# A change to a kernel

A Trainium2 kernel in raw Bass. Each change is traced through the code before it is run; then its result is given, and at the end why.

## The inputs

From the reference program:

~~~python
kernel_name = 'mk_conv_seq_d2_conv_nhwc256_r2_77eefb'
~~~

The reference program's inputs, by name, type and shape:

~~~text
x: float32 [2, 128, 128, 128]
L0_conv_n1_g: float32 [128]
L0_conv_n1_b: float32 [128]
L0_conv_n2_g: float32 [128]
L0_conv_n2_b: float32 [128]
L0_conv_w1: float32 [2, 8, 16, 16]
L0_conv_b1: float32 [2, 8, 16]
L0_conv_w2: float32 [2, 8, 16, 16]
L0_conv_b2: float32 [2, 8, 16]
L0_conv_mw1: float32 [128, 512]
L0_conv_mb1: float32 [512]
L0_conv_mw2: float32 [512, 128]
L0_conv_mb2: float32 [128]
L1_conv_n1_g: float32 [128]
L1_conv_n1_b: float32 [128]
L1_conv_n2_g: float32 [128]
L1_conv_n2_b: float32 [128]
L1_conv_w1: float32 [2, 8, 16, 16]
L1_conv_b1: float32 [2, 8, 16]
L1_conv_w2: float32 [2, 8, 16, 16]
L1_conv_b2: float32 [2, 8, 16]
L1_conv_mw1: float32 [128, 512]
L1_conv_mb1: float32 [512]
L1_conv_mw2: float32 [512, 128]
L1_conv_mb2: float32 [128]
~~~

## The kernel

This version passes the check below. Parts that the changes do not touch are left out, as marked.

~~~python
from contextlib import ExitStack
import numpy as np
import concourse.bass as bass
from concourse import mybir
F32 = mybir.dt.float32
F32R = mybir.dt.float32r
I32 = mybir.dt.int32
ALU = mybir.AluOpType
ACT = mybir.ActivationFunctionType
P = 128
IMAGES, LAYERS = 2, 2
H = W = C = 128
HALF = C // 2
BLOCK = 16
BLOCKS = HALF // BLOCK
LATENT = 4 * C
CHUNKS = LATENT // P
KWS = W // 2
ROWS = 4
TILES = H // ROWS
TOK = ROWS * W
GROUP = 4
CGROUPS = C // GROUP
BATCHES = KWS // GROUP
UNITS = 2 * BATCHES + 2
# ... lines 26 to 29 left out
STEPS = [(layer, image) for layer in range(LAYERS) for image in range(IMAGES)]
LAG = 2
PAIRS = TILES // 2
RS = PAIRS + LAG
PRO_ACT = (7, 6, 6, 3)
CONSTS = 7 * P + 2 * BLOCKS
# ... lines 36 to 41 stand in the diff
SPEC_IN = 16 * 4
RAW_IN = MLP_IN = 16 * 2
X_CREDIT = 2
def row_of():
    h = np.arange(P)
    h[:HALF], h[HALF] = np.arange(1, HALF + 1), 0
    return h
def dft_constants():
# ... lines 50 to 52 left out
    scale = 1 / np.sqrt(P)
# ... lines 54 to 71 left out
class Chain:
    def __init__(self, eng, sem):
        self.eng, self.sem, self.base, self.trip, self.n = eng, sem, 0, None, 0
    def add(self, ins):
        ins.then_inc(self.sem, 1)
        self.n += 1
    def settle(self):
        at = self.base + self.n
        self.eng.wait_ge(self.sem, at if self.trip is None else self.trip * self.per + at)
# ... lines 81 to 85 left out
def afno(nc, x, consts, params, out):
    ctx = ExitStack()
    with ctx:
        top = [(nc.sbuf_base + 63) // 64 * 64]
        def at(name, shape, offset, dtype=F32):
            return nc.alloc_sbuf_tensor_at(name, shape, dtype, offset=offset)
        def size(shape):
            return int(np.prod(shape[1:])) * 4
        def sb(name, shape, dtype=F32):
            offset = top[0]
            top[0] = (offset + size(shape) + 31) // 32 * 32
# ... lines 97 to 111 stand in the diff
        w1s = sb("w1s", [P, 2, 2, 2, HALF])
        w2s = sb("w2s", [P, 2, 2, HALF])
        wraw = sb("wraw", [P, 2, 2, 2, BLOCK])
        vectors = sb("vectors", [P, 4, 2])
# ... lines 116 to 118 left out
        gain1 = sb("gain1", [P, C])
# ... lines 120 to 122 left out
        stats = sb("stats", [P, 2, 4 * ROWS, 3])
        rstd = sb("rstd", [P, 2, 4 * ROWS])
        var = sb("var", [P, 4 * ROWS])
        nt0 = sb("nt0", [P, 4 * ROWS])
        gz0 = sb("gz0", [P, ROWS, C])
        xout_at = top[0]
# ... lines 129 to 135 stand in the diff
        vsb = at("vsb", [P, 2, GROUP, 2, HALF], o); o += size(vsb.shape)
        csb = at("csb", [P, 2, GROUP, 2, HALF], o); o += size(csb.shape)
# ... lines 138 to 147 stand in the diff
        gel = at("gel", [P, 2, CHUNKS, TOK], o); o += size(gel.shape)
        mw1h = at("mw1h", [P, LATENT], o, F32R); o += size(mw1h.shape)
        mw1l = at("mw1l", [P, LATENT], o, F32R); o += size(mw1l.shape)
# ... lines 151 to 165 stand in the diff
        spec_built, dc_mm, spec_done = sem("spec_built"), sem("dc_mm"), sem("spec_done")
        st_pro, z_dve, z_act, gz_done, r_done, r_dve = (
            sem(n) for n in ("st_pro", "z_dve", "z_act", "gz_done", "r_done", "r_dve"))
        s1_mm, a_act, a_dve = (sem(n) for n in ("s1_mm", "a_act", "a_dve"))
        s2_mm, m1_mm, m2_mm = sem("s2_mm"), sem("m1_mm"), sem("m2_mm")
        g_out, e_out, u_out, o_out, v_out, y_done = (
            sem(n) for n in ("g_out", "e_out", "u_out", "o_out", "v_out", "y_done"))
        t_edge, x_mm = sem("t_edge"), sem("x_mm")
        ih_mm, v_act, v_dve = sem("ih_mm"), sem("v_act"), sem("v_dve")
        mlp_w, mlp_b_mm, mlp_b = sem("mlp_w"), sem("mlp_b_mm"), sem("mlp_b")
        iw_mm, h2_done, rs_done = sem("iw_mm"), sem("h2_done"), sem("rs_done")
        hn_done, t_mm, hi_out, lo_out = sem("hn_done"), sem("t_mm"), sem("hi_out"), sem("lo_out")
        f1_mm, gelu_out, f2_mm, x_out, mb2_done, z_new = (
            sem("f1_mm"), sem("gelu_out"), sem("f2_mm"), sem("x_out"), sem("mb2_done"), sem("z_new"))
# ... lines 180 to 185 stand in the diff
        def tile_of(j, r):
            t = 2 * j + r // 2
            return t * -1 + (TILES - 1) if r % 2 else t
        def rows(dram, h0, n):
            return dram[bass.ds(h0, n), :, :].rearrange("h w c -> w h c")
        def transfers(sp, dram, tile, j, r, done, row0, store):
            last = isinstance(j, int) and 4 * j + r == TILES - 1
            h0 = tile_of(j, r) * ROWS + (1 if r % 2 == 0 or last else 0)
# ... lines 194 to 196 left out
            for far, near, signal in whole:
                sp.dma_start(far if store else near, near if store else far).then_inc(signal, 16)
        block = ctx.enter_context(nc.Block())
        def inverse_std(dve, chain, m2, v, y, t):
# ... lines 201 to 203 left out
            for _ in range(3):
# ... lines 205 to 207 left out
                chain.add(dve.tensor_tensor(t, t, v, ALU.mult))
                chain.settle()
                chain.add(dve.scalar_tensor_tensor(y, t, 1.5, y, ALU.add, ALU.mult))
            chain.settle()
        def spectrum_of(n):
# ... lines 213 to 234 stand in the diff
                p = params[layer]
                sp.dma_start(wraw[:, :, :, :, :], p["blocks"]).then_inc(spec_in, 16)
                sp.dma_start(vectors[:, 0:3, :], p["vectors"]).then_inc(spec_in, 16)
                b2 = p["b2"].unsqueeze(0).to_broadcast([P, 2, 2, HALF])
                sp.dma_start(b2rep[:, :, :, :], b2).then_inc(spec_in, 16)
                sp.dma_start(betarow[0:1, :], p["n1_b"]).then_inc(spec_in, 16)
            def load_gain(layer):
                sp.dma_start(gain1[:, :], params[layer]["n1_g"].to_broadcast([P, C])).then_inc(gain_in, 16)
            def load_raw(layer):
                sp.dma_start(mw1raw[:, :], params[layer]["mw1"]).then_inc(raw_in, 16)
                sp.dma_start(columns[:, :], params[layer]["columns"]).then_inc(raw_in, 16)
            def load_mlp(layer):
                p = params[layer]
                sp.dma_start(mw2[:, :, :], p["mw2"].rearrange("(m k) c -> k m c", m=CHUNKS)).then_inc(mlp_in, 16)
# ... lines 249 to 269 stand in the diff
                    load_spectral(layer + 1)
                def load(j, r):
                    sp.wait_ge(r_done, R_POOL0 + TILES * s + 4 * j + r - 3)
                    transfers(sp, source[s + 1], xnext[:, r], j, r, xn_in[r], row0_in, False)
                def store(j, r):
                    sp.wait_ge(x_out, X_CREDIT + TILES * s + 4 * j + r + 1)
                    transfers(sp, target[s], xout[:, r % 2], j, r, x_st[r % 2], row0_st, True)
# ... lines 277 to 295 stand in the diff
        @block.tensor
        def _(pe):
            def dc_bias(n):
                pe.wait_ge(spec_built, n + 1)
                if n:
                    pe.wait_ge(h2_done, TILES * IMAGES * n)
                for q in range(2):
                    mm = pe.matmul(ps[:, 7, q:q + 1], w1s[0:HALF, 0, q].rearrange("p r c -> p (r c)"),
                                   beta64[0:HALF, q:q + 1], start=(q == 0), stop=True, skip_group_check=True)
                mm.then_inc(dc_mm, 1)
            def dft_w(s):
                if s:
                    pe.wait_ge(z_new, TILES * s)
                else:
                    pe.wait_ge(z_dve, Z_DVE0)
                    pe.wait_ge(z_act, sum(PRO_ACT))
                for cg in range(CGROUPS):
# ... lines 313 to 319 stand in the diff
                g, q = spectrum_of(n), n % 2
                b = g // 2
                if g >= 2:
# ... lines 323 to 329 stand in the diff
                g, q = spectrum_of(n), n % 2
                alone = n in (2, 3)
                if not alone:
                    pe.wait_ge(g_out, 2 * BATCHES * s + g + 1)
                if n >= 2:
                    pe.wait_ge(u_out, UNITS * s + n - 1)
# ... lines 336 to 340 left out
                even, odd = (w1s[:, i, q].rearrange("p r c -> p (r c)") for i in range(2))
                if alone:
                    dst = ps[:, 2 + q, 0:P].rearrange("p (j k) -> p j k", j=1)
                    mm = both(dst, nyq[HALF:P, q].rearrange("p (j k) -> p j k", j=1), odd[HALF:P], even[HALF:P], True)
                else:
                    dst = ps[:, 2 + q].rearrange("p (j k) -> p j k", j=GROUP)
                    src = gsb[:, q]
                    if g >= 2:
                        mm = both(dst, src, even, odd, True)
                    else:
                        both(dst[:, 1:], src[:, 1:], even, odd, True)
                        both(dst[:, 0:1], src[0:HALF, 0:1], even[0:HALF], odd[0:HALF], False)
                        mm = pe.matmul(ps[:, 2 + q, 0:1], IDENT, dcbias[:, q:q + 1], start=False, stop=True,
                                       skip_group_check=True)
                mm.then_inc(m1_mm, 1)
# ... lines 356 to 364 left out
            def filter_(s):
# ... lines 366 to 369 left out
                for a in (a_act, a_dve):
                    pe.wait_ge(a, CGROUPS // 2 * (s + 1))
                dft_h(s, 1)
                pe.wait_ge(spec_done, 1 + s // IMAGES)
# ... lines 374 to 382 left out
            def edges(s):
                pe.wait_ge(t_edge, s + 1)
                for i, m in enumerate((REVERSE, IDENT)):
                    mm = pe.matmul(ps[:, 6, 0:2 * C], m, tedge[:, i].rearrange("p k c -> p (k c)"),
                                   start=(i == 0), stop=(i == 1))
                mm.then_inc(x_mm, 1)
            def idft_h(s):
                pe.wait_ge(y_done, (UNITS + 1) * (s + 1) - 1)
                for cg in range(CGROUPS):
                    if cg == CGROUPS // 2:
                        pe.wait_ge(y_done, (UNITS + 1) * (s + 1))
                    if cg >= 4:
                        pe.wait_ge(v_dve if cg % 2 else v_act, CGROUPS // 2 * s + (cg - 4) // 2 + 1)
# ... lines 396 to 402 stand in the diff
                for m in range(CHUNKS):
                    mm = pe.matmul(ps[:, 5, m:m + 1], mw1raw[:, P * m:P * m + P], beta2[:, 0:1],
                                   start=(m == 0), stop=(m == CHUNKS - 1), skip_group_check=True)
# ... lines 406 to 413 stand in the diff
                    pe.matmul(dst[:, :, 1:], DO, odd[:, :, 1:], start=True, stop=True, skip_group_check=True)
                    mm = pe.matmul(dst[:, :, 0], DE, odd[:, :, 0], start=False, stop=True, skip_group_check=True)
                else:
                    mm = pe.matmul(ps[:, 7], DO, odd, start=True, stop=True)
                mm.then_inc(iw_mm, 1)
            def turn(s, n, r):
# ... lines 420 to 422 left out
                for i in range(ROWS):
                    mm = pe.transpose(ps[:, 4 + r % 2, P * i:P * i + P], hn[:, r % 2, i, :], IDENT)
                mm.then_inc(t_mm, 1)
# ... lines 426 to 435 left out
            def fc2(s, n, r, m):
                pe.wait_ge(gelu_out, CHUNKS * TILES * s + CHUNKS * n + m + 1)
                if m == 0:
                    pe.wait_ge(x_out, X_CREDIT + TILES * s + n - 1)
                for i in range(ROWS):
                    mm = pe.matmul(ps[:, r % 2, P * i:P * i + P], gel[:, r % 2, m, P * i:P * i + P], mw2[:, m, :],
                                   start=(m == 0 and i == 0), stop=(m == CHUNKS - 1), skip_group_check=True)
                if m == CHUNKS - 1:
                    mm.then_inc(f2_mm, 1)
            def mlp(s):
                pe.wait_ge(h2_done, TILES * s)
                for half in range(2):
                    for v in (v_act, v_dve):
                        pe.wait_ge(v, CGROUPS // 2 * s + CGROUPS // 4 * (half + 1))
# ... lines 450 to 456 stand in the diff
                idft_w(s, 1)
                turn(s, 0, 0)
# ... lines 459 to 465 left out
                def tile(j, r):
                    n = 4 * j + r
                    known = n if isinstance(j, int) else 4
# ... lines 469 to 488 left out
                mlp(s)
        @block.scalar
# ... lines 491 to 497 stand in the diff
                    act.copy(nyq[HALF:P, q], ps[HALF:P, q, 0:P])
                else:
                    act.wait_ge(m1_mm, UNITS * s + n - 1)
                act.copy(gsb[:, q].rearrange("p j k -> p (j k)"), ps[:, q]).then_inc(g_out, 1)
            def e_copy(s, n, q, kws=GROUP):
                act.wait_ge(m1_mm, UNITS * s + n + 1)
                src = ps[:, 2 + q].rearrange("p (j k) -> p j k", j=GROUP)
                act.copy(usb[:, q, 0:kws, 0:EVEN], src[:, 0:kws, 0:EVEN]).then_inc(e_out, 1)
            def o_relu(s, n, q, kws=GROUP, first=False):
                act.wait_ge(u_out, UNITS * s + n + 1)
                if not first:
                    act.wait_ge(m2_mm, UNITS * s + n - 1)
                dst = osb[:, q, 0:kws, :].rearrange("p j k -> p (j k)")
                src = usb[:, q, 0:kws, :].rearrange("p j k -> p (j k)")
# ... lines 512 to 518 stand in the diff
                    act.wait_ge(rs_done, RS * s + 2 * j + r // 2 + 1)
# ... lines 520 to 526 stand in the diff
                if part:
                    ins.then_inc(hn_done, 1)
            def hi(s, n, r):
                act.wait_ge(t_mm, TILES * s + n + 1)
                act.copy(hth[:, r % 2, :], ps[:, 4 + r % 2]).then_inc(hi_out, 1)
            def gelu(s, n, r, m):
# ... lines 533 to 535 left out
                act.activation(gel[:, r % 2, m, :], ps[:, 2 + m % 2], ACT.Gelu, bias=mb1f[:, m:m + 1]).then_inc(
# ... lines 537 to 539 left out
            for b in range(TILES // PB):
                act.wait_ge(st_pro, b + 1)
# ... lines 542 to 559 stand in the diff
                    e_copy(s, q, q)
                    o_relu(s, q, q, first=True)
# ... lines 562 to 578 left out
                act.wait_ge(y_done, (UNITS + 1) * (s + 1))
# ... lines 580 to 613 left out
        def _(dve):
# ... lines 615 to 641 left out
            def bn(buf, row, to):
                for i in range(ROWS - 2, -1, -2):
                    src = buf[:, bass.ds(row + i, 2), :].rearrange("p h c -> p c h")
                    ins = dve.bn_stats(to[:, i:i + 2, :].rearrange("p h k -> p (h k)"), src)
                return ins
            dve.wait_ge(mask_in, 16)
            dve.nop().then_inc(x_out, X_CREDIT)
            build_spectral(0)
            for b in range(TILES // PB):
                dve.wait_ge(x_in[b], 16)
                if b == TILES // PB // 2:
                    dve.wait_ge(row0_in, 16)
                h0 = PB * ROWS * b
# ... lines 655 to 661 stand in the diff
                                                 ALU.mult, ALU.mult))
                own.settle()
                dve.nop().then_inc(st_pro, 1)
# ... lines 665 to 676 stand in the diff
                    dve.wait_ge(z_dve, Z_DVE0)
                    dve.wait_ge(z_act, sum(PRO_ACT))
# ... lines 679 to 687 stand in the diff
                u = usb[:, q, 0:kws, :]
                ops = (ALU.add, ALU.subtract) if kws > 1 else (ALU.subtract, ALU.add)
                dve.tensor_tensor(u[:, :, EVEN:], u[:, :, 1:KWS], odd, ops[1])
                ins = dve.tensor_tensor(u[:, :, 1:KWS], u[:, :, 1:KWS], odd, ops[0])
                ins.then_inc(u_out, 1)
            def shrink(s, n, b, q, kws=GROUP):
                dve.wait_ge(m2_mm, UNITS * s + n + 1)
                bias = b2rep[:, q].rearrange("p r c -> p (r c)").unsqueeze(1).to_broadcast([P, kws, P])
                v = vsb[:, q].rearrange("p j r c -> p j (r c)")[:, 0:kws]
                cl = csb[:, q].rearrange("p j r c -> p j (r c)")[:, 0:kws]
                src = ps[:, 4 + q, 0:P * kws].rearrange("p (j k) -> p j k", j=kws)
                dve.tensor_tensor(v, src, bias, ALU.add).then_inc(v_out, 1)
                dve.wait_ge(v_out, UNITS * s + n + 1)
                own.add(dve.tensor_scalar(cl, v, -LAM, LAM, ALU.max, ALU.min))
                own.settle()
                v, cl = vsb[:, q], csb[:, q]
                if kws == 1 or isinstance(b, int) and b == 0:
                    edge = yedge[:, 0 if kws > 1 else 1, :, :, q]
                    ins = dve.tensor_tensor(edge, v[:, 0], cl[:, 0], ALU.subtract)
                    if kws == 1:
# ... lines 708 to 716 stand in the diff
                dve.wait_ge(y_done, (UNITS + 1) * s + 4)
                own.settle()
                shift = yedge[0:1, 0, 0].rearrange("p c q -> p q c")
                own.add(dve.tensor_tensor(shift, shift, betarow[0:1, :].rearrange("p (q c) -> p q c", q=2), ALU.add))
                own.settle()
                for i, op in enumerate((ALU.add, ALU.subtract)):
                    ins = dve.tensor_tensor(tedge[:, i], yedge[:, :, 0].rearrange("p k c q -> p k (c q)"),
                                            yedge[:, :, 1].rearrange("p k c q -> p k (c q)"), op)
# ... lines 725 to 735 stand in the diff
                own.settle()
                dve.scalar_tensor_tensor(mw1l[:, :], mw1raw[:, :], gain2[:, 0:1], mw1h[:, :].bitcast(F32),
                                         ALU.mult, ALU.subtract).then_inc(mlp_w, 1)
            def shift_bias(s):
                dve.wait_ge(mlp_b_mm, s + 1)
                dve.tensor_tensor(mb1f[:, :], ps[:, 5, 0:CHUNKS], mb1[:, :], ALU.add).then_inc(mlp_b, 1)
# ... lines 742 to 748 stand in the diff
                if last:
                    dve.tensor_tensor(low[:, 0:1], odd[:, 0:1], low[:, 0:1], ALU.add)
                    own.add(dve.tensor_tensor(low[:, 1:], even[:, 2::-1], low[:, 1:], ALU.add))
                    own.settle()
                    dve.tensor_tensor(top[:, 0:3], odd[:, :0:-1], top[:, 0:3], ALU.add)
                    ins = dve.tensor_tensor(low[:, 1:], low[:, 1:], odd[:, 1:], ALU.subtract)
                else:
# ... lines 756 to 758 left out
                    ins = dve.tensor_tensor(low, low, odd, ALU.subtract)
                ins.then_inc(h2_done, 2)
# ... lines 761 to 764 left out
            def x_new(s, i, r):
                n = 4 * i + r
                known = n if isinstance(i, int) else 4
                dve.wait_ge(f2_mm, TILES * s + n + 1)
                dve.wait_ge(mb2_done, TILES * s + n + 1)
                if not (s == 0 and known < 2):
# ... lines 771 to 794 stand in the diff
                            for r in (1, 3):
                                a_out(s, q, j, r)
                            residual(R_POOL0 + q * CGROUPS // 8 + j)
                    else:
                        with dve.Fori(0, CGROUPS // 8) as j:
# ... lines 800 to 823 left out
                dve.wait_ge(y_done, (UNITS + 1) * (s + 1))
# ... lines 825 to 827 left out
                def pair(i, h):
                    q = 2 * i + h
                    known = q if isinstance(i, int) else 4
                    main = known < PAIRS
# ... lines 832 to 836 left out
                    if 1 <= known <= PAIRS:
                        lower(s, 2 * q - 2, (2 * h - 2) % 4)
                    if known >= 3:
                        x_new(s, i + (2 * h - 5) // 4, (2 * h - 5) % 4)
# ... lines 841 to 847 stand in the diff
                        for e in range(2):
                            dve.wait_ge(xn_in[2 * h + e], 16 * (TILES // 4 * s + i))
                            if isinstance(i, int) and 2 * (q - LAG) + e == TILES - 1:
                                dve.wait_ge(row0_in, 16 * (s + 2))
                            rows_ = slice((2 + e) * ROWS, (3 + e) * ROWS)
                            ins = bn(xnext[:, 2 * h + e], 0, stats[:, h, rows_, :])
                    if main or nxt:
                        own.add(ins)
                        own.settle()
                        a, b = 0 if main else 2 * ROWS, 4 * ROWS if nxt else 2 * ROWS
                        inverse_std(dve, own, stats[:, h, a:b, 2], var[:, a:b], rstd[:, h, a:b], nt0[:, a:b])
                        dve.scalar_tensor_tensor(shift[:, h, a:b], stats[:, h, a:b, 1], -1.0, rstd[:, h, a:b],
                                                 ALU.mult, ALU.mult).then_inc(rs_done, 1)
                    if 1 <= known <= PAIRS:
# ... lines 862 to 873 stand in the diff
                        pair(i, h)
                own.leave(PAIRS // 2 - 1)
                for q in range(PAIRS - 2, PAIRS + LAG):
# ... lines 877 to 889 stand in the diff
                who = 0 if t % PB < PB - PRO_ACT[t // PB] else 1
                done[who] += 1
                pool.wait_ge((z_dve, z_act)[who], done[who])
# ... lines 893 to 901 stand in the diff
                    pool.wait_ge(gain_in, 16 * 2)
                pool.wait_ge(mlp_in, MLP_IN * (s + 1))
                def z_rows(j, r):
# ... lines 905 to 922 stand in the diff
                        h0 = ROWS * tile_of(j - 1, r)
# ... lines 924 to 945 stand in the diff
def kernel(**inputs):
    import numpy as _np
# ... lines 948 to 952 left out
    def given(name, a):
        a = _np.ascontiguousarray(a)
        arrays[f"in_{name}_dram"] = a
        return nc.dram_tensor(f"in_{name}_dram", a.shape, _mybir.dt.from_np(a.dtype), kind="ExternalInput").ap()
    def laid_out(layer):
# ... lines 958 to 960 left out
        def by_row(w):
            return w.reshape(2, 2, HALF, BLOCK).transpose(2, 0, 1, 3)
# ... lines 963 to 981 left out
~~~

## The check

Each version is built for the chip and then run in the instruction-level simulator with its race detector on. The run must end, and the outputs must be finite and agree with the reference within bounds. A version can fail by a data race, a semaphore race, a deadlock, NaN or inf, wrong values, a read of memory that it has not written, or a refusal by the build. The simulator fills memory that was never written with NaN and refuses most reads of bytes that still belong to an earlier tile.

## Change 1, to the kernel above

~~~diff
--- before.py
+++ after.py
@@ -36,6 +36,7 @@
 EVEN = KWS + 1
 PB = 8
 R_DVE = 8
+EARLY = 13
 R_POOL0 = TILES - R_DVE
 LAST = H // 2
 Z_DVE0 = TILES - sum(PRO_ACT)
@@ -97,15 +98,28 @@
             return at(name, shape, offset, dtype)
         def sem(name):
             return ctx.enter_context(nc.semaphore(name))
-        resid = sb("resid", [P, H, C])
-        zbuf_at = top[0]
-        zbuf = sb("zbuf", [P, H, C])
-        spec_at = top[0]
-        spec = sb("spec", [P, KWS, 2, 2, HALF])
-        spec_end = top[0]
-        yspec = spec[:, :, :, :, :].rearrange("p k a b d -> p (k a b d)").rearrange(
-            "p (k c q) -> p k c q", c=HALF, q=2)
-        zc = zbuf[:, :, :].rearrange("p h c -> p (h c)").rearrange("p (t h e) -> p t h e", h=H, e=2)
+        work_at = top[0]
+        first = sb("first", [P, H, C])
+        work_end = top[0]
+        arena_at = [0, 0]
+        arena = [None, None]
+        for i in range(2):
+            arena_at[i] = top[0]
+            arena[i] = sb(f"arena{i}", [P, H, C])
+        flat = [a[:, :, :].rearrange("p h c -> p (h c)") for a in arena]
+        paired = [a.rearrange("p (t h e) -> p t h e", h=H, e=2) for a in flat]
+        spectra = [a.rearrange("p (k a b d) -> p k a b d", a=2, b=2, d=HALF) for a in flat]
+        columns_of = [a.rearrange("p (q c k) -> p q c k", q=2, c=HALF) for a in flat]
+        def rows_of(s):
+            return paired[s % 2]
+        def spec_of(s):
+            return spectra[(s + 1) % 2]
+        def y_of(s):
+            return columns_of[s % 2]
+        def v_of(s):
+            return paired[(s + 1) % 2]
+        def resid_of(s):
+            return arena[s % 2]
         cst = sb("cst", [P, CONSTS])
         FW, FH, IH, DE, DO, IDENT, REVERSE = (cst[:, i * P:(i + 1) * P] for i in range(7))
         mask = cst[:, 7 * P:].rearrange("p (s b) -> p s b", s=2)
@@ -129,7 +143,7 @@
         xout = sb("xout", [P, 2, ROWS, C])
         assert top[0] <= nc.sbuf_usable_end, (top[0], nc.sbuf_usable_end)
         mw1raw = at("mw1raw", [P, LATENT], xout_at + size([P, ROWS, C]))
-        o = zbuf_at
+        o = work_at
         gsb = at("gsb", [P, 2, GROUP, P], o); o += size(gsb.shape)
         usb = at("usb", [P, 2, GROUP, P], o); o += size(usb.shape)
         osb = at("osb", [P, 2, GROUP, P], o); o += size(osb.shape)
@@ -138,10 +152,10 @@
         nyq = at("nyq", [P, 2, P], o); o += size(nyq.shape)
         yedge = at("yedge", [P, 2, 2, HALF, 2], o); o += size(yedge.shape)
         tedge = at("tedge", [P, 2, 2, C], o); o += size(tedge.shape)
-        assert o <= spec_at
-        o = spec_at
+        assert o <= work_at + EARLY * size([P, ROWS, C])
+        o = work_at
         xnext = at("xnext", [P, 4, ROWS, C], o); o += size(xnext.shape)
-        gz = at("gz", [P, 2, ROWS, C], o); o += size(gz.shape)
+        gz = at("gz", [P, 4, ROWS, C], o); o += size(gz.shape)
         hn = at("hn", [P, 2, ROWS, C], o); o += size(hn.shape)
         hth = at("hth", [P, 2, TOK], o, F32R); o += size(hth.shape)
         htl = at("htl", [P, 2, TOK], o, F32R); o += size(htl.shape)
@@ -151,15 +165,16 @@
         mw2 = at("mw2", [P, CHUNKS, C], o); o += size(mw2.shape)
         mb2rep = at("mb2rep", [P, C], o); o += size(mb2rep.shape)
         shift = at("shift", [P, 2, 4 * ROWS], o); o += size(shift.shape)
-        assert o <= spec_end
+        assert o <= work_end
+        o = arena_at[1]
         pst = at("pst", [P, TILES * ROWS, 3], o); o += size(pst.shape)
         prs = at("prs", [P, TILES * ROWS], o); o += size(prs.shape)
         pnm = at("pnm", [P, TILES * ROWS], o); o += size(pnm.shape)
         pva = at("pva", [P, PB * ROWS], o); o += size(pva.shape)
         pn0 = at("pn0", [P, PB * ROWS], o); o += size(pn0.shape)
-        assert o <= spec_end
         ps = ctx.enter_context(nc.psum_tensor("ps", [P, 8, 512], F32))
         between = nc.dram_tensor("between", [IMAGES, H, W, C], F32).ap()
+        aside = nc.dram_tensor("aside", [IMAGES, TILES, W, ROWS, C], F32).ap()
         cst_in, mask_in = sem("cst_in"), sem("mask_in")
         x_in = [sem(f"x_in{b}") for b in range(TILES // PB)]
         spec_in, gain_in, raw_in, mlp_in = sem("spec_in"), sem("gain_in"), sem("raw_in"), sem("mlp_in")
@@ -180,6 +195,9 @@
         xn_in = [sem(f"xn_in{i}") for i in range(4)]
         x_st = [sem(f"x_st{i}") for i in range(2)]
         row0_in, row0_st = sem("row0_in"), sem("row0_st")
+        early_st, late_st = sem("early_st"), sem("late_st")
+        gz_st = [sem(f"gz_st{i}") for i in range(4)]
+        resid_in = [sem(f"resid_in{i}") for i in range(3)]
         dve_own = sem("dve_own")
         source = [x[0], x[1], between[0], between[1]]
         target = [between[0], between[1], out[0], out[1]]
@@ -213,22 +231,23 @@
             return n if isinstance(n, int) and n < 2 else n - 2
         def place(c):
             return c % HALF, c // HALF
-        def evict_a(copy, q, cg, r):
-            dst = spec[:, :, q, :, bass.ds(GROUP * cg, GROUP)]
+        def evict_a(copy, s, q, cg, r):
+            dst = spec_of(s)[:, :, q, :, bass.ds(GROUP * cg, GROUP)]
             return copy(dst, ps[:, 2 + r].rearrange("p (i k r) -> p k r i", i=GROUP, r=2))
         def pairs(row):
             return row.rearrange("p (t e) -> p t e", e=2)
-        def zrow(h):
-            return zc[:, :, bass.ds(h, 1), :].rearrange("p t h e -> p t (h e)")
+        def zrow(s, h):
+            return rows_of(s)[:, :, bass.ds(h, 1), :].rearrange("p t h e -> p t (h e)")
+        RESID_IN = (16 * 4, 16 * 4, 16 * (TILES - 8))
         def by_row(tile):
             return tile.rearrange("p h (t e) -> p h t e", e=2)
-        def ztile(h0):
-            return zc[:, :, bass.ds(h0, ROWS), :].rearrange("p t h e -> p h t e")
+        def ztile(s, h0):
+            return rows_of(s)[:, :, bass.ds(h0, ROWS), :].rearrange("p t h e -> p h t e")
         def gains(g):
             return pairs(g).unsqueeze(1).to_broadcast([P, ROWS, C // 2, 2])
-        def evict_v(copy, cg, r):
+        def evict_v(copy, s, cg, r):
             n = GROUP // 2
-            return copy(zc[:, bass.ds(n * cg, n), :, :], ps[:, r].rearrange("p (t e h) -> p t h e", t=n, e=2))
+            return copy(v_of(s)[:, bass.ds(n * cg, n), :, :], ps[:, r].rearrange("p (t e h) -> p t h e", t=n, e=2))
         @block.sync
         def _(sp):
             def load_spectral(layer):
@@ -249,21 +268,38 @@
                 sp.dma_start(mb2rep[:, :], p["mb2"].to_broadcast([P, C])).then_inc(mlp_in, 16)
             n = PB * ROWS
             load_spectral(0)
-            sp.dma_start(resid[:, 0:n, :], rows(source[0], 1, n)).then_inc(x_in[0], 16)
+            sp.dma_start(first[:, 0:n, :], rows(source[0], 1, n)).then_inc(x_in[0], 16)
             load_gain(0)
-            sp.dma_start(resid[:, n:2 * n, :], rows(source[0], n + 1, n)).then_inc(x_in[1], 16)
-            sp.dma_start(resid[:, HALF, :], source[0][0]).then_inc(row0_in, 16)
-            sp.dma_start(resid[:, HALF + 1:3 * n, :], rows(source[0], HALF + 1, n - 1)).then_inc(x_in[2], 16)
-            sp.dma_start(resid[:, 3 * n:, :], rows(source[0], 3 * n, n)).then_inc(x_in[3], 16)
+            sp.dma_start(first[:, n:2 * n, :], rows(source[0], n + 1, n)).then_inc(x_in[1], 16)
+            sp.dma_start(first[:, HALF, :], source[0][0]).then_inc(row0_in, 16)
+            sp.dma_start(first[:, HALF + 1:3 * n, :], rows(source[0], HALF + 1, n - 1)).then_inc(x_in[2], 16)
+            sp.dma_start(first[:, 3 * n:, :], rows(source[0], 3 * n, n)).then_inc(x_in[3], 16)
+            def slot_of(t):
+                return 2 * t if t < TILES // 2 else 2 * (TILES - 1 - t) + 1
+            for t in range(TILES):
+                if t < R_POOL0:
+                    sp.wait_ge(r_done, t + 1)
+                else:
+                    sp.wait_ge(r_dve, t - R_POOL0 + 1)
+                sp.dma_start(aside[0, slot_of(t)], first[:, ROWS * t:ROWS * t + ROWS, :]).then_inc(
+                    early_st if t < EARLY else late_st, 16)
+            def put_aside(s, j, r):
+                sp.wait_ge(r_done, R_POOL0 + TILES * s + 4 * j + r + 1)
+                to = aside[(s + 1) % 2, bass.ds(4 * j + r, 1)].rearrange("t w h c -> w (t h) c")
+                sp.dma_start(to, gz[:, r]).then_inc(gz_st[r], 16)
             for s, (layer, _) in enumerate(STEPS):
                 last = s == len(STEPS) - 1
-                sp.wait_ge(r_done, R_POOL0 + TILES * s)
                 if s:
                     for i in range(2):
                         sp.wait_ge(x_st[i], 16 * (TILES // 2) * s)
                     sp.wait_ge(row0_st, 16 * s)
+                    for r in range(4):
+                        sp.wait_ge(gz_st[r], 16 * (TILES // 4) * s)
+                else:
+                    sp.wait_ge(early_st, 16 * EARLY)
+                    sp.wait_ge(late_st, 16 * (TILES - EARLY))
                 load_raw(layer)
-                sp.wait_ge(ih_mm, CGROUPS * (s + 1))
+                sp.wait_ge(y_done, (UNITS + 1) * (s + 1))
                 load_mlp(layer)
                 if not last and STEPS[s + 1][0] != layer:
                     load_gain(layer + 1)
@@ -277,19 +313,29 @@
                 if not last:
                     for r in range(4):
                         load(0, r)
+                for n in range(TILES):
+                    sp.wait_ge(ih_mm, CGROUPS * s + n + 1)
+                    sp.dma_start(resid_of(s)[:, ROWS * n:ROWS * n + ROWS, :], aside[s % 2, n]).then_inc(
+                        resid_in[min(n // 4, 2)], 16)
+                if not last:
                     with sp.Fori(1, TILES // 4 - 1) as j:
                         for r in range(4):
                             store(j - 1, r)
                             load(j, r)
+                            put_aside(s, j - 1, r)
                     for r in range(4):
                         store(TILES // 4 - 2, r)
                         load(TILES // 4 - 1, r)
+                        put_aside(s, TILES // 4 - 2, r)
+                    for r in range(4):
+                        store(TILES // 4 - 1, r)
+                        put_aside(s, TILES // 4 - 1, r)
                 else:
                     with sp.Fori(0, TILES // 4 - 1) as j:
                         for r in range(4):
                             store(j, r)
-                for r in range(4):
-                    store(TILES // 4 - 1, r)
+                    for r in range(4):
+                        store(TILES // 4 - 1, r)
             for i in range(2):
                 sp.wait_ge(x_st[i], 16 * (TILES // 2) * len(STEPS))
             sp.wait_ge(row0_st, 16 * len(STEPS))
@@ -313,7 +359,7 @@
                     if cg >= 4:
                         pe.wait_ge(a_dve if cg % 2 else a_act, CGROUPS // 2 * s + (cg - 4) // 2 + 1)
                     for i in range(GROUP):
-                        mm = pe.matmul(ps[:, 2 + cg % 4, P * i:P * i + P], zc[:, (GROUP * cg + i) // 2, :, i % 2], FW,
+                        mm = pe.matmul(ps[:, 2 + cg % 4, P * i:P * i + P], rows_of(s)[:, (GROUP * cg + i) // 2, :, i % 2], FW,
                                        start=True, stop=True)
                     mm.then_inc(s1_mm, 1)
             def dft_h(s, n):
@@ -323,7 +369,7 @@
                     pe.wait_ge(g_out, 2 * BATCHES * s + g - 1)
                 for i in range(GROUP):
                     mm = pe.matmul(ps[:, q, P * i:P * i + P],
-                                   spec[:, GROUP * b + i, q].rearrange("p r c -> p (r c)"), FH,
+                                   spec_of(s)[:, GROUP * b + i, q].rearrange("p r c -> p (r c)"), FH,
                                    start=True, stop=True)
                 mm.then_inc(s2_mm, 1)
             def mix1(s, n):
@@ -396,7 +442,7 @@
                     for i in range(GROUP):
                         ch, q = place(GROUP * cg + i)
                         mm = pe.matmul(ps[:, cg % 4, P * i:P * i + P],
-                                       yspec[:, :, ch, q], IH, start=True, stop=True)
+                                       y_of(s)[:, q, ch, :], IH, start=True, stop=True)
                     mm.then_inc(ih_mm, 1)
             def mlp_bias(s):
                 pe.wait_ge(raw_in, RAW_IN * (s + 1))
@@ -406,8 +452,8 @@
                 mm.then_inc(mlp_b_mm, 1)
             def idft_w(s, p):
                 pe.wait_ge(h2_done, TILES * s + 2 * p)
-                even = zc[:, :, bass.ds(p * ROWS, ROWS), :]
-                odd = zc[:, :, bass.ds(p * -ROWS + (H - ROWS), ROWS), :]
+                even = v_of(s)[:, :, bass.ds(p * ROWS, ROWS), :]
+                odd = v_of(s)[:, :, bass.ds(p * -ROWS + (H - ROWS), ROWS), :]
                 pe.matmul(ps[:, 6], DE, even, start=True, stop=True)
                 if isinstance(p, int) and p == PAIRS - 1:
                     dst = ps[:, 7].rearrange("p (t h e) -> p t h e", h=ROWS, e=2)
@@ -450,7 +496,7 @@
                     t = slice(HALF // 2 * half, HALF // 2 * half + HALF // 2)
                     for bank, m, h0 in ((6, DE, 0), (7, DO, H - ROWS)):
                         dst = ps[:, bank, TOK // 2 * half:TOK // 2 * half + TOK // 2]
-                        mm = pe.matmul(dst, m, zc[:, t, h0:h0 + ROWS, :], start=(half == 0), stop=True,
+                        mm = pe.matmul(dst, m, v_of(s)[:, t, h0:h0 + ROWS, :], start=(half == 0), stop=True,
                                        skip_group_check=True)
                 mm.then_inc(iw_mm, 1)
                 mlp_bias(s)
@@ -491,7 +537,7 @@
         def _(act):
             def a_out(s, q, j, r):
                 act.wait_ge(s1_mm, CGROUPS * s + CGROUPS // 2 * q + 4 * j + r + 1)
-                evict_a(act.copy, q, 4 * j + r, r).then_inc(a_act, 1)
+                evict_a(act.copy, s, q, 4 * j + r, r).then_inc(a_act, 1)
             def g_copy(s, n, q, first=False):
                 act.wait_ge(s2_mm, 2 * BATCHES * s + spectrum_of(n) + 1)
                 if first:
@@ -512,7 +558,7 @@
                 act.activation(dst, src, ACT.Relu, bias=b1v[:, q:q + 1]).then_inc(o_out, 1)
             def v_out_(s, cg, r):
                 act.wait_ge(ih_mm, CGROUPS * s + cg + 1)
-                evict_v(act.copy, cg, r).then_inc(v_act, 1)
+                evict_v(act.copy, s, cg, r).then_inc(v_act, 1)
             def normal(s, j, r, part):
                 n = 4 * j + r
                 if part == 0:
@@ -520,7 +566,7 @@
                     if not (isinstance(j, int) and n < 2):
                         act.wait_ge(t_mm, TILES * s + n - 1)
                 for i in (2 * part, 2 * part + 1):
-                    row = resid[:, bass.ds(ROWS * tile_of(j, r) + i, 1), :].rearrange("p h c -> p (h c)")
+                    row = resid_of(s)[:, bass.ds(ROWS * n + i, 1), :].rearrange("p h c -> p (h c)")
                     ins = act.activation(hn[:, r % 2, i, :], row, ACT.Identity,
                                          bias=shift[:, r // 2, r % 2 * ROWS + i:r % 2 * ROWS + i + 1],
                                          scale=rstd[:, r // 2, r % 2 * ROWS + i:r % 2 * ROWS + i + 1])
@@ -542,18 +588,23 @@
                 for t in range(PB - PRO_ACT[b], PB):
                     for i in range(ROWS):
                         h = (PB * b + t) * ROWS + i
-                        ins = act.activation(zrow(h), pairs(resid[:, h, :]), ACT.Identity,
+                        ins = act.activation(zrow(0, h), pairs(first[:, h, :]), ACT.Identity,
                                              bias=pnm[:, h:h + 1], scale=prs[:, h:h + 1])
                     ins.then_inc(z_act, 1)
             for s in range(len(STEPS)):
                 if s:
-                    act.wait_ge(r_done, R_POOL0 + TILES * s)
+                    act.wait_ge(x_out, X_CREDIT + TILES * s)
                 for q in range(2):
                     with act.Fori(0, CGROUPS // 8) as j:
                         for r in (0, 2):
                             a_out(s, q, j, r)
-                act.wait_ge(r_done, R_POOL0 + TILES * s)
-                act.wait_ge(r_dve, R_DVE)
+                if s:
+                    for r in range(4):
+                        act.wait_ge(gz_st[r], 16 * (TILES // 4) * s)
+                else:
+                    act.wait_ge(r_done, R_POOL0)
+                    act.wait_ge(r_dve, R_DVE)
+                    act.wait_ge(early_st, 16 * EARLY)
                 for q in range(2):
                     g_copy(s, q, q, first=True)
                 for q in range(2):
@@ -655,7 +706,7 @@
                 own_rows = slice(h0, h0 + PB * ROWS)
                 for t in range(PB):
                     h = h0 + ROWS * t
-                    own.add(bn(resid, h, pst[:, h:h + ROWS, :]))
+                    own.add(bn(first, h, pst[:, h:h + ROWS, :]))
                 own.settle()
                 inverse_std(dve, own, pst[:, own_rows, 2], pva[:, :], prs[:, own_rows], pn0[:, :])
                 own.add(dve.scalar_tensor_tensor(pnm[:, own_rows], pst[:, own_rows, 1], -1.0, prs[:, own_rows],
@@ -665,12 +716,12 @@
                 for t in range(PB - PRO_ACT[b]):
                     for i in range(ROWS):
                         h = h0 + ROWS * t + i
-                        ins = dve.tensor_scalar(zrow(h), pairs(resid[:, h, :]), pst[:, h, 1:2], prs[:, h:h + 1],
+                        ins = dve.tensor_scalar(zrow(0, h), pairs(first[:, h, :]), pst[:, h, 1:2], prs[:, h:h + 1],
                                                 ALU.subtract, ALU.mult)
                     ins.then_inc(z_dve, 1)
             def a_out(s, q, j, r):
                 dve.wait_ge(s1_mm, CGROUPS * s + CGROUPS // 2 * q + 4 * j + r + 1)
-                evict_a(dve.tensor_copy, q, 4 * j + r, r).then_inc(a_dve, 1)
+                evict_a(dve.tensor_copy, s, q, 4 * j + r, r).then_inc(a_dve, 1)
             def residual(t):
                 if t == R_POOL0:
                     dve.wait_ge(gain_in, 16)
@@ -679,9 +730,9 @@
                 else:
                     dve.wait_ge(r_dve, t - R_POOL0)
                 h = slice(ROWS * t, ROWS * t + ROWS)
-                own.add(dve.tensor_tensor(by_row(gz0[:, :, :]), ztile(ROWS * t), gains(gain1[:, :]), ALU.mult))
+                own.add(dve.tensor_tensor(by_row(gz0[:, :, :]), ztile(0, ROWS * t), gains(gain1[:, :]), ALU.mult))
                 own.settle()
-                dve.tensor_tensor(resid[:, h, :], resid[:, h, :], gz0[:, :, :], ALU.add).then_inc(r_dve, 1)
+                dve.tensor_tensor(first[:, h, :], first[:, h, :], gz0[:, :, :], ALU.add).then_inc(r_dve, 1)
             def combine(s, n, q, kws=GROUP):
                 dve.wait_ge(e_out, UNITS * s + n + 1)
                 odd = ps[:, 2 + q].rearrange("p (j k) -> p j k", j=GROUP)[:, 0:kws, EVEN:]
@@ -708,9 +759,10 @@
                         ins.then_inc(y_done, 1)
                         return
                     own.add(ins)
-                    dst, v, cl = yspec[:, 2:2 * GROUP, :, q], v[:, 1:], cl[:, 1:]
+                    dst, v, cl = y_of(s)[:, q, :, 2:2 * GROUP], v[:, 1:], cl[:, 1:]
                 else:
-                    dst = yspec[:, bass.ds(2 * GROUP * b, 2 * GROUP), :, q]
+                    dst = y_of(s)[:, q, :, bass.ds(2 * GROUP * b, 2 * GROUP)]
+                dst = dst.rearrange("p c k -> p k c")
                 v, cl = (t.rearrange("p j r c -> p (j r) c") for t in (v, cl))
                 dve.tensor_tensor(dst, v, cl, ALU.subtract).then_inc(y_done, 1)
             def edges(s):
@@ -725,11 +777,14 @@
                 ins.then_inc(t_edge, 1)
             def edges_out(s):
                 dve.wait_ge(x_mm, s + 1)
-                dve.tensor_scalar(yspec[:, 0:2].rearrange("p r c q -> p (r c q)"), ps[:, 6, 0:2 * C], 0.5, None,
-                                  ALU.mult).then_inc(y_done, 1)
+                dst = y_of(s)[:, :, :, 0:2].rearrange("p q c r -> p r q c")
+                src = ps[:, 6, 0:2 * C].rearrange("p (r c q) -> p r q c", r=2, q=2)
+                for r in range(2):
+                    ins = dve.tensor_scalar(dst[:, r], src[:, r], 0.5, None, ALU.mult)
+                ins.then_inc(y_done, 1)
             def v_out_(s, cg, r):
                 dve.wait_ge(ih_mm, CGROUPS * s + cg + 1)
-                evict_v(dve.tensor_copy, cg, r).then_inc(v_dve, 1)
+                evict_v(dve.tensor_copy, s, cg, r).then_inc(v_dve, 1)
             def split_weights(s):
                 dve.wait_ge(raw_in, RAW_IN * (s + 1))
                 own.add(dve.tensor_scalar(mw1h[:, :], mw1raw[:, :], gain2[:, 0:1], None, ALU.mult))
@@ -742,7 +797,7 @@
             def h2(s, i, h):
                 dve.wait_ge(iw_mm, PAIRS * s + 2 * i + h + 1)
                 last = isinstance(i, int) and 2 * i + h == PAIRS - 1
-                top, low = (by_row(resid[:, bass.ds(ROWS * tile_of(i, 2 * h + e), ROWS), :]) for e in range(2))
+                top, low = (by_row(resid_of(s)[:, bass.ds(ROWS * (4 * i + 2 * h + e), ROWS), :]) for e in range(2))
                 even = ps[:, 6].rearrange("p (t h e) -> p h t e", h=ROWS, e=2)
                 odd = ps[:, 7].rearrange("p (t h e) -> p h t e", h=ROWS, e=2)
                 own.add(dve.tensor_tensor(top, even, top, ALU.add))
@@ -771,24 +826,17 @@
                     dve.wait_ge(x_st[r % 2], 16 * (TILES // 2 * s) + (n - r % 2) * 8)
                 if s and known == 1:
                     dve.wait_ge(row0_st, 16 * s)
-                t = resid[:, bass.ds(ROWS * tile_of(i, r), ROWS), :].rearrange("p h c -> p (h c)")
+                t = resid_of(s)[:, bass.ds(ROWS * n, ROWS), :].rearrange("p h c -> p (h c)")
                 dve.tensor_tensor(xout[:, r % 2].rearrange("p h c -> p (h c)"), ps[:, r % 2], t, ALU.add).then_inc(
                     x_out, 1)
-            def last_tile(s, last):
+            def last_tile(s):
                 dve.wait_ge(f2_mm, TILES * (s + 1))
                 dve.wait_ge(mb2_done, TILES * (s + 1))
                 dve.wait_ge(x_st[1], 16 * (TILES // 2 * (s + 1) - 1))
-                t = resid[:, LAST:LAST + ROWS, :].rearrange("p h c -> p (h c)")
+                t = resid_of(s)[:, ROWS * (TILES - 1):, :].rearrange("p h c -> p (h c)")
                 dve.tensor_tensor(xout[:, 1].rearrange("p h c -> p (h c)"), ps[:, 1], t, ALU.add).then_inc(x_out, 1)
-                if not last:
-                    dve.wait_ge(x_out, X_CREDIT + TILES * (s + 1))
-                    dve.wait_ge(gz_done, R_POOL0 + TILES * (s + 1))
-                    dve.tensor_tensor(resid[:, LAST:LAST + ROWS, :], xnext[:, 3], gz[:, 1], ALU.add).then_inc(
-                        r_done, 1)
             for s in range(len(STEPS)):
                 last = s == len(STEPS) - 1
-                if s:
-                    dve.wait_ge(r_done, R_POOL0 + TILES * s)
                 for q in range(2):
                     if s == 0:
                         for j in range(CGROUPS // 8):
@@ -841,7 +889,7 @@
                     if main:
                         dve.wait_ge(h2_done, TILES * s + 2 * q + 2)
                         for e in range(2):
-                            ins = bn(resid, tile_of(i, 2 * h + e) * ROWS, stats[:, h, e * ROWS:(e + 1) * ROWS, :])
+                            ins = bn(resid_of(s), (4 * i + 2 * h + e) * ROWS, stats[:, h, e * ROWS:(e + 1) * ROWS, :])
                     if nxt and known >= 4:
                         dve.wait_ge(z_new, TILES * s + 2 * q - 6)
                     if nxt:
@@ -862,12 +910,15 @@
                         lower(s, 2 * q - 1, (2 * h - 1) % 4)
                     if known >= 2:
                         x_new(s, i + (2 * h - 4) // 4, 2 * h)
+                dve.wait_ge(resid_in[0], RESID_IN[0] * (s + 1))
                 pair(0, 0)
                 split_weights(s)
                 shift_bias(s)
                 pair(0, 1)
+                dve.wait_ge(resid_in[1], RESID_IN[1] * (s + 1))
                 pair(1, 0)
                 pair(1, 1)
+                dve.wait_ge(resid_in[2], RESID_IN[2] * (s + 1))
                 with dve.Fori(2, PAIRS // 2 - 1) as i:
                     own.enter(i, 2 * 14, 2)
                     for h in range(2):
@@ -877,13 +928,13 @@
                     pair(q // 2, q % 2)
                 if s + 1 < len(STEPS) and STEPS[s + 1][0] != STEPS[s][0]:
                     build_spectral(STEPS[s + 1][0])
-                last_tile(s, last)
+                last_tile(s)
         @block.gpsimd
         def _(pool):
-            def scale(h0, tmp):
-                pool.tensor_tensor(by_row(tmp), ztile(h0), gains(gain1[:, :]), ALU.mult).then_inc(gz_done, 1)
-            def residual(h0, xtile, tmp):
-                pool.tensor_tensor(resid[:, h0, :], xtile, tmp, ALU.add).then_inc(r_done, 1)
+            def scale(s, h0, tmp):
+                pool.tensor_tensor(by_row(tmp), ztile(s, h0), gains(gain1[:, :]), ALU.mult).then_inc(gz_done, 1)
+            def residual(to, xtile, tmp):
+                pool.tensor_tensor(to, xtile, tmp, ALU.add).then_inc(r_done, 1)
             pool.wait_ge(gain_in, 16)
             done = [0, 0]
             for t in range(R_POOL0):
@@ -893,9 +944,9 @@
                 if t >= 2:
                     pool.wait_ge(r_done, t - 1)
                 h = slice(ROWS * t, ROWS * t + ROWS)
-                scale(ROWS * t, xout[:, t % 2])
+                scale(0, ROWS * t, xout[:, t % 2])
                 pool.wait_ge(gz_done, t + 1)
-                residual(h, resid[:, h, :], xout[:, t % 2])
+                residual(first[:, h, :], first[:, h, :], xout[:, t % 2])
             for s in range(len(STEPS)):
                 last = s == len(STEPS) - 1
                 if not last and STEPS[s + 1][0] != STEPS[s][0]:
@@ -905,18 +956,17 @@
                     h0 = ROWS * tile_of(j, r)
                     for k in range(ROWS):
                         row = (2 + r % 2) * ROWS + k
-                        ins = pool.tensor_scalar(zrow(h0 + k), pairs(xnext[:, r, k, :]), rstd[:, r // 2, row:row + 1],
+                        ins = pool.tensor_scalar(zrow(s + 1, h0 + k), pairs(xnext[:, r, k, :]), rstd[:, r // 2, row:row + 1],
                                                  shift[:, r // 2, row:row + 1], ALU.mult, ALU.add)
                     ins.then_inc(z_new, 1)
                 def bias(s, j, r):
-                    t = resid[:, bass.ds(ROWS * tile_of(j, r), ROWS), :]
+                    t = resid_of(s)[:, bass.ds(ROWS * (4 * j + r), ROWS), :]
                     b = mb2rep[:, :].unsqueeze(1).to_broadcast([P, ROWS, C])
                     pool.tensor_tensor(t, t, b, ALU.add).then_inc(mb2_done, 1)
                 def tile(j, r):
                     n = 4 * j + r
                     known = n if isinstance(j, int) else 8
                     nxt = not last
-                    main = known < TILES
                     m = n - 4
                     again = nxt and known >= 4
                     if again:
@@ -924,22 +974,16 @@
                         pool.wait_ge(rs_done, RS * s + 2 * j + r // 2 + 1)
                         z_rows(j - 1, r)
                         pool.wait_ge(z_new, TILES * s + m + 1)
-                        pool.wait_ge(r_done, R_POOL0 + TILES * s + m - 1)
-                        scale(h0, gz[:, r % 2])
-                    if again and known == TILES + 2:
-                        z_rows(j - 1, 3)
-                        pool.wait_ge(z_new, TILES * (s + 1))
-                        pool.wait_ge(r_done, R_POOL0 + TILES * s + m)
-                        scale(LAST, gz[:, 1])
-                    if again:
-                        pool.wait_ge(gz_done, R_POOL0 + TILES * s + m + 1)
-                        pool.wait_ge(x_out, X_CREDIT + TILES * s + m + 1)
+                        if s or m >= 4:
+                            pool.wait_ge(gz_st[r], 16 * (TILES // 4 * s + j - 1))
+                        scale(s + 1, h0, gz[:, r])
                     if 2 <= known <= TILES + 1:
                         pool.wait_ge(hn_done, TILES * s + n - 1)
                         bias(s, j + (r - 2) // 4, (r - 2) % 4)
                     if again:
-                        residual(bass.ds(h0, ROWS), xnext[:, r], gz[:, r % 2])
-                for n in range(TILES + 3):
+                        pool.wait_ge(gz_done, R_POOL0 + TILES * s + m + 1)
+                        residual(gz[:, r], xnext[:, r], gz[:, r])
+                for n in range(TILES + 4):
                     tile(n // 4, n % 4)
     return nc
 _PARAMS = ["n1_g", "n1_b", "n2_g", "n2_b", "w1", "b1", "w2", "b2", "mw1", "mb1", "mw2", "mb2"]
~~~

### Trace

1. Hunks in order.
- Constants: `EARLY = 13`.
- Memory: `resid`/`zbuf`/`spec` become `first` and two arenas, with views `rows_of`, `spec_of`, `y_of`, `v_of`, `resid_of` chosen by step parity.
- Overlays: both scratch sets start at `work_at`, `gz` grows to 4 slots, and `pst`..`pn0` move to `arena_at[1]`. DRAM `aside` is new.
- Semaphores: `early_st`, `late_st`, `gz_st[4]`, `resid_in[3]`.
- Helpers take `s`.
- SP: loads into `first`, stores to `aside`, `put_aside`, resid reloads, new waits at the step top, `load_mlp` after `y_done`.
- PE: view changes only.
- ACT: views; waits on `x_out`, `gz_st`, `early_st`.
- DVE: views, y stored as (q c k), `edges_out` as two ops, `last_tile` shortened, `resid_in` waits.
- Pool: no write-back into resid; `gz[:, r]`, all 32 tiles, loop to `TILES + 4`.

2. Space. Three 64 KiB buffers replace three of 64 KiB. The first overlay is gsb, usb, osb, vsb, csb at 4 KiB each (20), nyq 1, yedge 2, tedge 2: 25600 bytes against `EARLY * 2048` = 26624. The second is xnext 8, gz 8, hn 4, hth 4, htl 4, gel 16, mw1h 2, mw1l 2, mw2 2 KiB, plus 640 bytes: about 51 of 64 KiB. Both asserts hold.

3. Does scratch overwrite `first` before it is saved? Tile t is stored after `r_done >= t+1` (t<24) or `r_dve >= t-23`. ACT waits `early_st` 16*13 before `g_copy`, and tiles 0 to 12 are exactly the first 26 KiB. The scratch written by DVE follows through g_out and the PE chain. Bytes past 26 KiB: SP waits `late_st` 16*19 before `load_raw`, `load_mlp` and the resid loads. DVE writes `shift` only after `resid_in[0]`, and `mw1h` after `raw_in`. Closed.

4. Arena at step 0. z is in arena 0 and spec in arena 1, where pst/prs/pnm lie. The first `a_out` waits `s1_mm`, and `dft_w(0)` waits all of z_dve and z_act, so the statistics have been read. y goes over z in arena 0: `dft_w` is finished by then, and the residual readers of z are covered by ACT's `r_done, R_POOL0` and `r_dve, R_DVE`, which precede g_out, hence m2_mm and shrink.

5. y layout and the reload. `place(4cg+i)` gives q=c//64, ch=c%64, so `y_of(s)[:, q, ch, :]` begins at flat c*128. Group cg reads [512cg, 512cg+512). Reload n writes [512n, 512n+512) after `ih_mm >= 32s+n+1`. Trips 0, 15 and 31 line up exactly. SP has also waited 35(s+1) on y_done, so no y write is left. Coverage in k: edges 0:2, batch 0 2:8, batch b 8b:8b+8. `edges_out` brings both sides to (r q c), and only its second op increments, on the same DVE queue.

6. Tile order. `tile_of` puts even n at n/2 and odd n at 31-(n-1)/2; `slot_of` inverts both (t=16 gives 31). h2, bn, normal, bias and x_new all index ROWS*n now, and `last_tile` takes ROWS*31. Values agree.

7. Partial reload waits. min(n//4,2) gives 4, 4 and 24 tiles, matching (64, 64, 384). Pairs 0 and 1 use tiles 0..3, pairs 2 and 3 use 4..7, the rest come later. The call of h2 inside `pair` is left out, but `pair` waits h2_done of its own q, and the indices agree.

8. gz slot reuse. Tile m=4(j-1)+r waits `gz_st[r] >= 16*(8s+j-1)`. At s=0: m=4 (j=2) waits 16, the store of m=0; m=28 (j=8) waits 112, seven stores, the seventh from `put_aside(6, r)` after the loop. At s=1, m=0 waits 128, all eight of step 0. One store per semaphore is in flight, so the skill's warning about DMAs sharing a semaphore is not triggered. Totals waited on early_st, late_st and resid_in cover every DMA in flight.

9. Removed waits. SP's `r_done` at the step top is replaced by gz_st, each of whose stores waited r_done; at s=0 by the early and late stores. gain1 is thus free at s=1. Pool's x_out wait protected resid, which Pool no longer overwrites. DVE's wait at the step top: its `a_out` writes arena[(s-1)%2], the old resid. Its own last read is `last_tile`, earlier on the same in-order queue and ahead of a write (no read-after-write there); Pool's bias and ACT's reads are finished through `mb2_done` and `f2_mm`, which `last_tile` waits on. ACT's `a_out` waits x_out 2+32s.

10. z over v, and z readers. `z_rows` for pair p runs after rs_done of pair p+2, whose DVE work follows h2(p), so idft_w(p) has read v. At j=8, 18s+17 and 18s+18 are within RS=18. In step s+1 y overwrites z; the last `scale` read precedes gz_st, which ACT waits on. r_done reaches 24+32 per step from Pool alone.

11. Deadlock? At SP trip j, `load(j, r)` and `put_aside(j-1, r)` both need r_done 24+32s+4j+r-3, tile m=4(j-1)+r, Pool n=4j+r, needing rs_done of pair 2j+r//2 and an earlier store. x_new(2q-5) in pair q needs store 2q-7, behind put_aside of 2q-8, Pool n=2q-4, rs_done of pair q-2: already past. x_new(2q-4) needs store 2q-6, behind m=2q-7, n=2q-3, again pair q-2. Tail: tile 31 needs store 29, behind `put_aside(7,0)`, Pool n=32, pair 16 and hn of tile 30, all before `last_tile`. No cycle.

12. DRAM `aside`. Step s reads half s%2 and writes the other; the reload follows the gz_st or early/late waits. Overwriting a half read one step earlier follows r_done, rs_done, resid_in. Closed.

13. Operand legality. `"t w h c -> w (t h) c"` merges t of count 1 with h of a non-matching stride; a count-1 dimension loses nothing, though whether the builder accepts it is not shown. Pool touches only SBUF, and the DMAs touch SBUF and DRAM.

14. Weighing: no fault is established. The riskiest access is the reload of resid over y while idft_h still runs, closed by `sp.wait_ge(ih_mm, CGROUPS * s + n + 1)` with identical 512-element slices. Some doubt stays on the count-1 grouping and the unseen lines. The forecast is a pass.

Verdict before the run: it passes the check (chance of passing: 80 in 100).

### Result

The version failed with a data race.

~~~text
RaceCondition: Single-core race (core 0)
WRITE(arena0_50) without proper synchronization with prior op READ(arena0_50) which is DVE instruction #882, but this WRITE is only synchronized with DVE instructions through #881.
Prior Instruction I-10967 : DVE TensorTensor wait:S[x_st0]>=240 out=[dt.float32@xout_67_set:[[1024, 128], [1, 512]]] in=[dt.float32@ps_set:[[4096, 128], [1, 512]], dt.float32@arena0_50_set+15360:[[16384, 128], [1, 512]]] op=AluOpType.add  update:S[x_out]++1
Current Instruction I-10982 : DVE TensorCopy out=[dt.float32@arena0_50_set:R[DVE_tmp_10989][[16384, 128], [256, 64], [64, 2], [1, 4]]] in=[dt.float32@ps_set+1536:[[4096, 128], [1, 128], [128, 4]]]  update:S[a_dve]++1
~~~

## Trying a fix

The prior read, DVE instruction #882, adds PSUM bank 0 to arena0 at element 15360 = 512 * 30. It waits `x_st0 >= 240` = 30 * 8: `x_new` of tile 30 in step 0. The write, a TensorCopy from bank 3 that increments `a_dve`, is DVE's `a_out` in step 1, where `spec_of(1)` is the arena that `resid_of(0)` named. DVE is known finished only through #881. Queue order on DVE does not prove that a read completed before a later write, so step 9's reason fails. The change deleted DVE's step-top wait on `r_done` and `last_tile`'s wait on `x_out`. The repair must cover tiles 30 and 31. A wait for `X_CREDIT + TILES * s` at the step top counts both, at every step after the first, matching ACT's printed wait.

~~~diff
--- before.py
+++ after.py
@@ -838,4 +838,6 @@
             for s in range(len(STEPS)):
                 last = s == len(STEPS) - 1
+                if s:
+                    dve.wait_ge(x_out, X_CREDIT + TILES * s)
                 for q in range(2):
                     if s == 0:
~~~

DVE itself issues all 32 increments of `x_out` per step before this wait, so the count 2 + 32s is reached without another engine and no deadlock arises. The next increment is issued after the wait, so the semaphore does not race. No space is used. Other reused regions recount as ordered through `gz_st`, `resid_in` and `late_st`. What remains is a fault in later steps or in the reloads that the first stop hid. Chance of passing: 80 in 100.

The patched version passed the check.

The pass confirms that DVE's missing wait was the only fault the check reports. The patch cures it; the patched version was not run on a chip. The forecast's "without another engine" holds from the moment DVE comes to the new wait: each `x_new` before it has by then passed its own waits for `f2_mm` and `mb2_done`. The arena swap stays whole. No other printed place needs mending.

## Why change 1 failed

The deciding rule comes from the message: issue order on VectorE does not count as synchronisation. Before the change, `evict_a` wrote `spec`, a buffer apart from `resid`, and DVE waited for `r_done` at the step top.

Chip harm is unclear. The Trainium skill's PSUM page calls the VectorE queue strict FIFO, and its VectorE page measures stale same-engine read-after-write; the case here is a write after a read.

The trace in hindsight. Step 9 went wrong. It found the hazard, naming the read in `last_tile`, then closed it with "earlier on the same in-order queue and ahead of a write (no read-after-write there)". Queue order was taken for completion, and the absence of a read-after-write for safety.

The printed code pointed the other way. The old `last_tile` read resid, then issued `dve.wait_ge(x_out, X_CREDIT + TILES * (s + 1))` before DVE wrote the same rows: a wait on DVE's own semaphore for just this hazard. The step noted ACT's x_out wait of 2+32s but not that DVE had lost its own. `mb2_done` and `f2_mm` cover Pool, ACT and PE, not DVE's reads of tiles 30 and 31.

To carry over. When buffers are made to swap roles between steps and a step-top wait is deleted, check that the completion of each engine's own last reads is ensured by an explicit drain or waited for, directly or through a signal that another engine gives after its own wait and that this engine waits on, before that engine overwrites what they read. Under this race detector, program order on VectorE does not replace that wait or drain.
